# A change to a kernel

A Trainium2 kernel in raw Bass. Each change is traced through the code before it is run; then its result is given, and at the end why.

## The inputs

From the reference program:

~~~python
kernel_name = 'mk_vit_tower_cls_d1_tok_img768_r4_6757f8'
~~~

The reference program's inputs, by name, type and shape:

~~~text
x: float32 [64, 3, 96, 96]
cls_tok: float32 [1, 1, 192]
L0_tok_W: float32 [192, 768]
L0_tok_b: float32 [192]
L0_tok_pos: float32 [1, 36, 192]
L0_attn_time_maa_x: float32 [1, 1, 192]
L0_attn_time_maa_w: float32 [1, 1, 192]
L0_attn_time_maa_k: float32 [1, 1, 192]
L0_attn_time_maa_v: float32 [1, 1, 192]
L0_attn_time_maa_r: float32 [1, 1, 192]
L0_attn_time_maa_g: float32 [1, 1, 192]
L0_attn_maa_w1: float32 [192, 160]
L0_attn_maa_w2: float32 [5, 32, 192]
L0_attn_time_decay: float32 [1, 1, 192]
L0_attn_decay_w1: float32 [192, 64]
L0_attn_decay_w2: float32 [64, 192]
L0_attn_lucid_temp: float32 [1, 12, 1, 1]
L0_attn_Wr: float32 [192, 192]
L0_attn_Wk: float32 [192, 192]
L0_attn_Wv: float32 [192, 192]
L0_attn_Wg: float32 [192, 192]
L0_attn_Wo: float32 [192, 192]
L0_attn_ln_w: float32 [192]
L0_attn_ln_b: float32 [192]
L0_ffn_w_fc: float32 [768, 192]
L0_ffn_b_fc: float32 [768]
L0_ffn_w_proj: float32 [192, 768]
L0_ffn_b_proj: float32 [192]
L0_ffn_alpha_e: float32 [3]
L0_ffn_alpha_r: float32 [3]
~~~

## The kernel

This version passes the check below. Parts that the changes do not touch are left out, as marked.

~~~python
from contextlib import ExitStack
import numpy as np
import concourse.bass as bass
from concourse import mybir
from concourse.alu_op_type import AluOpType as ALU
F32 = mybir.dt.float32
U32 = mybir.dt.uint32
ACT = mybir.ActivationFunctionType
B, CH, IMG, PATCH, D = 64, 3, 96, 16, 192
HP = IMG // PATCH
NPT = HP * HP
T = NPT + 1
MID = T // 2
H, K = 12, 16
HD = D // 2
FK = CH * PATCH * PATCH // 128
NB = 8
NC = B // NB
TC = NB * T
PC = NB * NPT
PP = NB // 2
TP = 64
Q = HD // 32
NMIX, MR = 5, 32
DDEC = 64
HT = H * T
NSYS = 128
NG = B // 2 * H // NSYS
GR = 2 * NSYS
W = T + K
# ... lines 31 to 38 left out
V_TOKB, V_CLS, V_MAA, V_TD, V_LNW, V_LNB, V_PAR, V_POS = 0, 2, 4, 16, 18, 20, 22, 24
# ... lines 40 to 42 left out
def pieces(first, n):
    a = first % GR
    m = min(n, GR - a)
    return [(a, 0, m)] + ([(0, m, n - m)] if m < n else [])
def bands(m):
# ... lines 48 to 59 stand in the diff
    for k in range(T - 1):
        n = len(bands(T - 1 - k))
        out += [(k, "outer", b) for b in range(n)] + [(k, "subtract", b) for b in range(min(n, 2))]
        out += [(k + 1, "recip", 0)] + [(k, "subtract", b) for b in range(2, n)]
# ... lines 64 to 78 stand in the diff
    def add(self, key, read):
        self.index[key] = len(self.tasks)
        self.tasks.append(read)
    def slot(self, key):
        return self.index[key] % self.slots
# ... lines 84 to 88 left out
def vit_tower(nc, patches, chan, wtok, w1, w2a, w2b, dw1, dw2, wkvrg, wo, wfc, bfc, wproj, bproj, alphas,
# ... lines 90 to 94 left out
    with ctx:
        def sem(name):
            return ctx.enter_context(nc.semaphore(name))
        def sb(name, shape, dt=F32, where=ctx):
            return where.enter_context(nc.sbuf_tensor(name, shape, dt))
# ... lines 100 to 110 left out
        tri_s = sb("tri_s", [128, T], U32)
# ... lines 112 to 119 left out
        sysm = sb("sysm", [NSYS, 2, 2, T, W])
        nrm = sb("nrm", [NSYS, 2, T])
        rdiag = sb("rdiag", [NSYS, 2, 2, T])
        outer = sb("outer", [NSYS, 2880])
        outer_b = sb("outer_b", [NSYS, 2 * (T - 1) * K])
# ... lines 125 to 154 left out
        at = sa("at", [128, PP, HT])
# ... lines 156 to 191 left out
        bank = [ctx.enter_context(nc.psum_tensor(f"bank{i}", [128, 1024], F32)) for i in range(4)]
# ... lines 193 to 196 left out
        pat_loaded, h_ready, h_spilled = sem("pat_loaded"), sem("h_ready"), sem("h_spilled")
        xc_ready, sq_ready, rstd_log, rstd_ready = sem("xc_ready"), sem("sq_ready"), sem("rstd_log"), sem("rstd_ready")
        xn_ready, nbr_ready, dx_ready, xxx_ready = sem("xn_ready"), sem("nbr_ready"), sem("dx_ready"), sem("xxx_ready")
        m_ready, prod_ready, xs_ready = sem("m_ready"), sem("prod_ready"), sem("xs_ready")
        dect_ready, ew_ready, cs_ready = sem("dect_ready"), sem("ew_ready"), sem("cs_ready")
        cdiff_ready, clip_ready, e_ready = sem("cdiff_ready"), sem("clip_ready"), sem("e_ready")
        k_ready, r_ready, v_ready = sem("k_ready"), sem("r_ready"), sem("v_ready")
        th_ready, gate_ready, gate_spilled = sem("th_ready"), sem("gate_ready"), sem("gate_spilled")
        decayed_ready, f_ready = sem("decayed_ready"), sem("f_ready")
        at_ready, at_spilled = sem("at_ready"), sem("at_spilled")
# ... lines 207 to 214 stand in the diff
        c1_made, c2_made = sem("c1_made"), sem("c2_made")
        y_ready, yT_ready, yc_ready, sqc_ready, rsc_log, rsc_ready = (sem("y_ready"), sem("yT_ready"), sem("yc_ready"),
                                                                      sem("sqc_ready"), sem("rsc_log"), sem("rsc_ready"))
        yn_ready, affine_ready, z_ready = sem("yn_ready"), sem("affine_ready"), sem("z_ready")
        h1_ready, hc_ready, sq2_ready, rs2_log, rs2_ready = (sem("h1_ready"), sem("hc_ready"), sem("sq2_ready"),
                                                             sem("rs2_log"), sem("rs2_ready"))
# ... lines 221 to 233 stand in the diff
            return next((g for g in range(NG) if group_chunk(g) == c3), None)
        def mix_count(c, n):
            return NMIX * c + n + 1
        def heads_count(c, p, q):
            return Q * (PP * c + p) + q + 1
        ring1, ring2, aux = Ring(1), Ring(2), Ring(2)
        for i in range(NC + 2):
            c1, c2, c3 = iteration(i)
# ... lines 242 to 254 left out
            if c3 is not None:
                for p in range(PP):
                    for q in range(Q):
                        aux.add(("heads", c3, p, q), (at_ready, heads_count(c3, p, q)))
                g = completed(c3)
                if g is not None:
# ... lines 261 to 270 stand in the diff
                    ringc2.add(("wo", d2), (h1_ready, d2 + 1))
                if d3 is not None:
                    ringc2.add(("fc", d3, 0), (hact_ready, FC // 2 * d3 + 1))
# ... lines 274 to 281 left out
                if d2 is not None:
                    ringc2.add(("lvar", d2), (rs2_log, d2 + 1))
                if d3 is not None:
                    ringc2.add(("fc", d3, 2), (hact_ready, FC // 2 * d3 + 3))
                if d1 is not None:
# ... lines 287 to 311 stand in the diff
            eng.wait_ge(aux_made, aux.made(("heads", NC - 1, PP - 1, Q - 1)))
            eng.wait_ge(decayed_ready, 4 * NC)
            eng.wait_ge(at_ready, Q * PP * NC)
            eng.wait_ge(r_ready, NC)
            eng.wait_ge(e_ready, 4 * NC)
            eng.wait_ge(clip_ready, 2 * NC)
            eng.wait_ge(gate_ready, NC)
            eng.wait_ge(h_spilled, 16 * NC)
            eng.wait_ge(gate_spilled, 16 * NC)
# ... lines 321 to 327 left out
        def _(sp):
# ... lines 329 to 336 left out
            for i in range(NC + 2):
                c1, c2, c3 = iteration(i)
# ... lines 339 to 347 left out
                if c3 is not None:
                    sp.wait_ge(at_ready, Q * PP * (c3 + 1))
                    for b2 in range(2):
                        sp.dma_start(at_dram[c3, b2], at[TP * b2:TP * b2 + T, :, :].rearrange("p a t -> p (a t)")
                                     ).then_inc(at_spilled, 16)
            phase_a_over(sp)
            for dst, src in ((wfc_s[:, :, :], wfc), (wpr_s[:, :, :], wproj), (bfc_s[:, :], bfc), (bpr_s[:, :], bproj),
# ... lines 355 to 362 stand in the diff
                        for b2 in range(2):
                            sp.dma_start(atc[TP * b2:TP * b2 + T, :, 0:HT],
                                         at_dram[d1, b2].rearrange("p (a t) -> p a t", a=PP)).then_inc(at_loaded, 16)
# ... lines 366 to 377 left out
        def _(pe):
# ... lines 379 to 382 left out
            r1 = pair_of(0)
# ... lines 384 to 486 left out
            for i in range(NC + 2):
                c1, c2, c3 = iteration(i)
# ... lines 489 to 551 left out
            def solution(g):
                for j in range(NTV // 2):
                    o = c1slot(("solution", g, j))
                    if j == 0:
                        pe.wait_ge(xpose_ready, g + 1)
                    for n in range(8):
                        last = nc.tensor.transpose(o[:, n // 4, 128 * (n % 4):128 * (n % 4 + 1)],
                                                   xpose[:, 8 * j + n, :, :].rearrange("p b t -> p (b t)"), ident_s[:, :])
                    last.then_inc(c1_made, 1)
            def apply_a(c):
# ... lines 562 to 564 left out
                for p in range(PP):
                    for b2 in range(2):
                        rows = slice(TP * b2, TP * b2 + T)
# ... lines 568 to 606 left out
            def ffn_out(c):
                o = c2slot(("proj", c))
                pe.wait_ge(hact_ready, FC // 2 * (c + 1))
                for n, t0, nt in tokens(c):
                    dst = o[0:nt, n // 2, D * (n % 2):D * (n % 2 + 1)]
                    for f in range(FC):
                        mm(dst, hact[:, f, t0:t0 + nt], wpr_s[:, f, :], f == 0, False)
                    for half in range(2):
# ... lines 615 to 624 stand in the diff
                    if d3 is not None:
                        ffn_in(d3, 0)
# ... lines 627 to 643 left out
        def _(act):
            r1, a = pair_of(0), nc.scalar.activation
# ... lines 646 to 704 left out
            def decay_factors(c, e):
# ... lines 706 to 709 left out
                src, scale = ((ew, 1.0), (ew, -1.0), (cs, -1.0), (cs, 1.0))[e]
# ... lines 711 to 721 left out
            def copy_r(c):
# ... lines 723 to 725 left out
                for par in range(2):
                    last = nc.scalar.activation(rpar[:, par], slot2(("r", c))[0:HD, :, 0:TC], ACT.Copy,
                                                scale=chan_s[:, V_PAR + par:V_PAR + par + 1])
                last.then_inc(r_ready, 1)
            def copy_matrices(c, p):
                first = H * (PP * c + p)
# ... lines 732 to 765 left out
            def prepare(g):
                act.wait_ge(prep_dve, 6 * g + 1)
                a(nrm[:, :, :], nrm[:, :, :], ACT.Sqrt).then_inc(prep_act, 1)
                act.wait_ge(prep_dve, 6 * g + 4)
                act.wait_ge(temp_ready, 1)
                a(sysm[:, g % 2, :, :, 0:T], sysm[:, g % 2, :, :, 0:T], ACT.Exp, scale=temp[:, g:g + 1]).then_inc(prep_act, 1)
            def solution_out(g):
                wait_solved(act, g)
                if g > 0:
                    act.wait_ge(c1_made, ringc1.made(("solution", g - 1, NTV // 2 - 1)))
                else:
                    act.wait_ge(c_memset, 1)
                for b2 in range(2):
                    last = nc.scalar.copy(xpose[:, :, b2, 0:T], sysm[:, g % 2, b2, :, T:W].rearrange("p t k -> p k t"))
                last.then_inc(xpose_ready, 1)
            def solution_in(g):
                for j in range(NTV // 2):
                    act.wait_ge(c1_made, ringc1.made(("solution", g, j)))
                    for n in range(2):
                        k0 = 8 * j + 4 * n
                        last = nc.scalar.copy(pv[:, g, :, k0:k0 + 4].rearrange("p s k -> p k s"),
                                              pair_of(1)[:, n, :].rearrange("p (k s) -> p k s", k=4))
# ... lines 788 to 800 stand in the diff
                    copy_matrices(c3, 1)
                if c1 is not None:
# ... lines 803 to 820 left out
                g = None if c3 is None else completed(c3)
                if g is not None and g < 2:
                    fill(g)
# ... lines 824 to 830 stand in the diff
                if c > 0:
                    act.wait_ge(c1_made, ringc1.made(("yT", c - 1)))
                nc.scalar.copy(ysb[:, :, :].rearrange("p (n m) d -> p n (m d)", n=2), c1p[:, :, 0:2 * D]
                               ).then_inc(y_ready, 1)
            def copy_yT(c):
                act.wait_ge(c1_made, ringc1.made(("yT", c)))
# ... lines 837 to 866 left out
            def inverse_std_h(c):
# ... lines 868 to 874 left out
                a(rs2[:, :], rs2[:, :], ACT.Exp, scale=-0.5).then_inc(rs2_ready, 1)
            def gelu(c, j):
# ... lines 877 to 881 left out
                for n in range(2):
                    f = 2 * j + n
# ... lines 884 to 895 stand in the diff
                    if d1 is not None:
                        copy_yT(d1)
                    if d2 is not None:
                        square_h(d2)
# ... lines 900 to 911 left out
        def _(pool):
            tt = nc.gpsimd.tensor_tensor
# ... lines 914 to 925 left out
            def mixed(c, n):
                pool.wait_ge(prod_ready, mix_count(c, n))
                slot = (NMIX * c + n) % 2
# ... lines 929 to 958 left out
            def decayed(c, e):
                pool.wait_ge(e_ready, 4 * c + e + 1)
                if e == 0:
                    pool.wait_ge(k_ready, c + 1)
                    pool.wait_ge(r_ready, c + 1)
                    if c > 0:
                        pool.wait_ge(aux_made, aux.made(("heads", c - 1, PP - 1, Q - 1)))
                f = ex[:, e % 2]
                if e % 2 == 0:
                    f2 = f.unsqueeze(1).broadcast_to([HD, 2, 2, TC])
                    last = tt(re[:, e // 2], rpar[:, :, :, :], f2, ALU.mult)
# ... lines 970 to 1017 stand in the diff
            nc.gpsimd.memset(ones_s[:, :], 1.0).then_inc(c_memset, 1)
            def gated(c):
                pool.wait_ge(affine_ready, c + 1)
                pool.wait_ge(gate_loaded, 16 * (c + 1))
# ... lines 1022 to 1033 stand in the diff
            r1 = pair_of(0)
            def slot2(key):
                return pair_of(1 + ring2.slot(key))
# ... lines 1037 to 1039 left out
            for half in range(2):
                ts(posb[:, half, :], chan_s[:, V_POS + NPT * half:V_POS + NPT * (half + 1)],
                   chan_s[:, V_TOKB + half:V_TOKB + half + 1], None, ALU.add).then_inc(prep_done, 1)
# ... lines 1043 to 1086 left out
            def product(c, n):
                key, m = ("mix", c, n), MIXES[n]
                dve.wait_ge(ring2_made, ring2.made(key))
                count = mix_count(c, n)
# ... lines 1091 to 1105 left out
            def clip(c):
                for n, x in enumerate((ew, cs)):
                    dve.wait_ge(cdiff_ready, 3 * c + 2 + n)
                    ts(x[:, :, :], x[:, :, :], -60.0, 60.0, ALU.max, ALU.min).then_inc(clip_ready, 1)
            def gated(c):
# ... lines 1111 to 1126 stand in the diff
            def prepare(g):
                m = sysm[:, g % 2, :, :, 0:T]
                n0 = 6 * g
                dve.wait_ge(sys_filled, NFILL * (g + 1))
                ts(nrm[:, :, :], diagonal(g), 1e-24, None, ALU.max).then_inc(prep_dve, 1)
                dve.wait_ge(prep_act, 2 * g + 1)
                nc.vector.reciprocal(nrm[:, :, :], nrm[:, :, :]).then_inc(prep_dve, 1)
                dve.wait_ge(prep_dve, n0 + 2)
                rows = nrm[:, :, :].unsqueeze(3).broadcast_to([NSYS, 2, T, T])
                cols = nrm[:, :, :].unsqueeze(2).broadcast_to([NSYS, 2, T, T])
                tt(m, m, rows, ALU.mult).then_inc(prep_dve, 1)
                dve.wait_ge(prep_dve, n0 + 3)
                tt(m, m, cols, ALU.mult).then_inc(prep_dve, 1)
                dve.wait_ge(prep_act, 2 * g + 2)
                ts(m, m, float(np.exp(-20.0)), float(np.exp(20.0)), ALU.max, ALU.min).then_inc(prep_dve, 1)
                dve.wait_ge(prep_dve, n0 + 5)
# ... lines 1143 to 1201 stand in the diff
                    embedded(c1)
                    if c1 == 0:
                        dve.wait_ge(w_loaded, 16 * 12)
                        ts(wo_s[:, :, :], wo_s[:, :, :], 0.5, None, ALU.mult).then_inc(prep_done, 1)
                        dve.wait_ge(temp_act, 3)
                        ts(lucid_s[:, :], lucid_s[:, :], 0.0, None, ALU.max).then_inc(prep_done, 1)
                        dve.wait_ge(prep_done, 4)
                        tt(temp[:, :], lucid_s[:, :], tmp3[:, 0, :], ALU.add).then_inc(temp_ready, 1)
# ... lines 1210 to 1255 stand in the diff
            tt(aij[:, :], alph_s[:, 0:1], alph_s[:, 1:2], ALU.mult).then_inc(prep_done, 1)
            dve.wait_ge(prep_done, 5)
            ts(adin[:, :], din_s[:, :], aij[:, 0:1], None, ALU.mult).then_inc(ffn_prep, 1)
# ... lines 1259 to 1262 left out
            tt(wpr_s[:, 0:2, :], wpr_s[:, 0:2, :], c1p[:, :, 0:D], ALU.mult).then_inc(ffn_prep, 1)
# ... lines 1264 to 1269 left out
            def centre_y(c):
                dve.wait_ge(c1_made, ringc1.made(("gmean", c)))
                if c > 0:
                    dve.wait_ge(z_ready, c)
                dve.wait_ge(yT_ready, c + 1)
                tt(yc[:, :, :], yT[:, :, :], c1p[0:HD, :, 0:TC], ALU.subtract).then_inc(yc_ready, 1)
            def normalise_y(c):
                dve.wait_ge(rsc_ready, c + 1)
                tt(yc[:, :, :], yc[:, :, :], rsc[:, :, :], ALU.mult).then_inc(yn_ready, 1)
            def residual(c):
                dve.wait_ge(c2_made, ringc2.made(("wo", c)))
                dve.wait_ge(hin_loaded, 16 * (c + 1))
                if c > 1:
                    dve.wait_ge(c2_made, ringc2.made(("proj", c - 2)))
                tt(h1[:, c % 2], hin[:, :, :], c2p[ringc2.slot(("wo", c))][0:HD, :, 0:TC], ALU.add).then_inc(h1_ready, 1)
            def centre_h(c):
                dve.wait_ge(c2_made, ringc2.made(("lmean", c)))
                if c > 0:
                    dve.wait_ge(sq2_ready, c)
                dve.wait_ge(h1_ready, c + 1)
                tt(hc[:, :, :], h1[:, c % 2], c2p[ringc2.slot(("lmean", c))][0:HD, 0:1, 0:TC].broadcast_to([HD, 2, TC]),
                   ALU.subtract).then_inc(hc_ready, 1)
            def normalise_h(c):
                dve.wait_ge(rs2_ready, c + 1)
                if c > 1:
                    dve.wait_ge(c2_made, ringc2.made(("fc", c - 2, FC // 2 - 1)))
                tt(hn[:, c % 2], hc[:, :, :], rs2[:, :].unsqueeze(1).broadcast_to([HD, 2, TC]), ALU.mult
                   ).then_inc(hn_ready, 1)
            def copy_out(c):
                dve.wait_ge(c2_made, ringc2.made(("proj", c)))
                if c > 0:
                    dve.wait_ge(out_stored, 16 * 3 * c)
                src = c2p[ringc2.slot(("proj", c))]
# ... lines 1303 to 1338 stand in the diff
    a = {k: np.asarray(v) for k, v in inputs.items()}
    def halves(v):
        v = v.reshape(v.shape[:-1] + (2, HD))
        return np.moveaxis(v, -1, 0)
    def rows(w):
# ... lines 1344 to 1351 left out
    heads = np.arange(HD) // K
# ... lines 1353 to 1383 left out
~~~

## The check

Each version is built for the chip and then run in the instruction-level simulator with its race detector on. The run must end, and the outputs must be finite and agree with the reference within bounds. A version can fail by a data race, a semaphore race, a deadlock, NaN or inf, wrong values, a read of memory that it has not written, or a refusal by the build. The simulator fills memory that was never written with NaN and refuses most reads of bytes that still belong to an earlier tile. The race detector takes semaphore waits and drains, with what follows from them, as order. Queue order serves between TensorE's matmuls and transposes, except in the row-tile case below; on another engine it does not order a compute instruction's write after an earlier compute instruction's read, whatever the distance. It also counts as data races, when nothing orders them, two engines on one PSUM bank and 32-partition quadrant, reads included; two matmuls from different row tiles of one tiling mode into one bank and quadrant; and two Pool instructions in which different Q7 cores both read or both write the same 16 partitions, the cores being counted from each operand's start partition. A wait on an engine's compute instruction covers its earlier compute instructions. Most reads of SBUF or PSUM bytes last written under another tensor's name are refused, padding included.

## Change 1, to the kernel above

~~~diff
--- before.py
+++ after.py
@@ -48,12 +48,14 @@
     n = 3 if m >= 24 else 2 if m >= 10 else 1
     cuts = [m * j // n for j in range(n + 1)]
     return list(zip(cuts[:-1], cuts[1:]))
-def cuts(n, work):
-    total, done, out = sum(work), 0, [0]
+def cuts(shares, work):
+    total, done, share, out = sum(work), 0, 0, [0]
+    ends = [sum(shares[:n + 1]) * total / sum(shares) for n in range(len(shares))]
     for i, w in enumerate(work):
         done += w
-        while len(out) <= n and done * n >= total * len(out):
+        while len(out) <= len(shares) and done >= ends[len(out) - 1] - w / 2:
             out.append(i + 1)
+    out[-1:] = [len(work)] if len(out) == len(shares) + 1 else [out[-1]] + [len(work)] * (len(shares) + 1 - len(out))
     return out
 def pivot_steps():
     out = [(0, "recip", 0), (0, "scale", 0)]
@@ -64,15 +66,25 @@
         if k + 1 < T - 1:
             out += [(k + 1, "scale", 0)]
     return out
-STEPS = pivot_steps()
-STEP_AT = {step: n for n, step in enumerate(STEPS)}
-def step_work(k, kind, band):
+DVE_COLS = (8, 8, 8)
+def back_steps():
+    return [(T, "rows", 0)] + [(k, kind, 0) for k in range(T - 1, 0, -1) for kind in ("back_outer", "back_subtract")]
+def dve_work(g, k, kind, band):
+    c = DVE_COLS[g]
     if kind in ("recip", "scale"):
         return 100
+    if kind == "rows":
+        return 70 + 2 * T * c
+    if kind in ("back_outer", "back_subtract"):
+        return 120 + 2 * k * c
     r0, r1 = bands(T - 1 - k)[band]
-    return 70 + 2 * (r1 - r0) * (W - k - 1 - r0)
-STEP_WORK = [step_work(*step) for step in STEPS]
-BACK_WORK = [k for k in range(T - 1, 0, -1)]
+    return 70 + 2 * (r1 - r0) * (T + c - k - 1 - r0)
+DVE_STEPS = [pivot_steps() + (back_steps() if c else []) for c in DVE_COLS]
+STEP_AT = [{step: n for n, step in enumerate(steps)} for steps in DVE_STEPS]
+DVE_WORK = [[dve_work(g, *step) for step in steps] for g, steps in enumerate(DVE_STEPS)]
+POOL_STEPS = [(k, kind, 0) for k in range(T - 1) for kind in ("outer", "subtract")] + back_steps()
+POOL_WORK = [200 + (T if kind == "rows" else T - 1 - k if kind in ("outer", "subtract") else k) * 36
+             for k, kind, _ in POOL_STEPS]
 class Ring:
     def __init__(self, slots):
         self.slots, self.tasks, self.index = slots, [], {}
@@ -207,8 +219,8 @@
         ring1_made, ring2_made, aux_made = sem("ring1_made"), sem("ring2_made"), sem("aux_made")
         sys_filled = sem("sys_filled")
         prep_dve, prep_act = sem("prep_dve"), sem("prep_act")
-        elim_step = sem("elim_step")
-        back_step = sem("back_step")
+        dve_step = sem("dve_step")
+        pool_step = sem("pool_step")
         xpose_ready, pv_ready = sem("xpose_ready"), sem("pv_ready")
         ffnw_loaded, c_memset, ffn_made, ffn_prep = sem("ffnw_loaded"), sem("c_memset"), sem("ffn_made"), sem("ffn_prep")
         at_loaded, gate_loaded, hin_loaded = sem("at_loaded"), sem("gate_loaded"), sem("hin_loaded")
@@ -221,13 +233,44 @@
         hn_ready, hact_ready, osb_ready, out_stored = sem("hn_ready"), sem("hact_ready"), sem("osb_ready"), sem("out_stored")
         NTG, NTV = -(-T // 4), K // 4
         NFILL = NTG + NTV
-        SLOTS = 12
-        SOLVE_AT = {0: (5, 3 * SLOTS, 3 * SLOTS), 1: (8, 2 * SLOTS, 5 * SLOTS // 2)}
-        SEGMENTS = ((0, 2), (2, 5), (5, 8))
-        def c_iterations(segment):
-            first, end = SEGMENTS[segment]
-            for j in range(first, end + 2):
-                yield tuple(j - d if first <= j - d < end else None for d in range(3))
+        DVE_SHARES = ((4,) + 4 * (4,) + (3,) + 3 * (4,) + (3, 4, 3, 4) + 3 * (4,) + (3, 4) + 3 * (4,) + (30,), 21 * (6,))
+        SLOTS, POOL_SLOTS, C_SLOTS = 21, 7, 7
+        DVE_PLACES = ((5 * SLOTS, 8 * SLOTS - 1), (8 * SLOTS, 11 * SLOTS), (11 * SLOTS, 15 * SLOTS - 6))
+        POOL_PACE, POOL_LAG = (4500, 12000), 1
+        def dve_plan():
+            plan = {}
+            for g, (first, end) in enumerate(DVE_PLACES):
+                c = cuts([DVE_SHARES[place >= SLOTS * (NC + 2)][place % SLOTS] for place in range(first, end)], DVE_WORK[g])
+                for n in range(end - first):
+                    plan.setdefault(first + n, []).append((g, c[n], c[n + 1]))
+            return plan
+        def pool_plan(plan):
+            given = {(g, n): place for place, parts in plan.items() for g, n0, n1 in parts for n in range(n0, n1)}
+            todo = [(g, n) for g in range(NG) if DVE_COLS[g] < K for n in range(len(POOL_STEPS))]
+            out, place = {}, 0
+            while todo:
+                work = 0
+                while todo and work < POOL_PACE[place >= POOL_SLOTS * (NC + 2)]:
+                    g, n = todo[0]
+                    k, kind, _ = POOL_STEPS[n]
+                    needed = {"outer": (k, "scale", 0), "rows": (T - 1, "recip", 0)}.get(kind)
+                    if needed and given[g, STEP_AT[g][needed]] * POOL_SLOTS > (place - POOL_LAG) * SLOTS:
+                        break
+                    parts = out.setdefault(place, [])
+                    if parts and parts[-1][0] == g:
+                        parts[-1] = (g, parts[-1][1], n + 1)
+                    else:
+                        parts.append((g, n, n + 1))
+                    work += POOL_WORK[n]
+                    todo.pop(0)
+                place += 1
+            return out
+        dve_parts = dve_plan()
+        pool_parts = pool_plan(dve_parts)
+        def c_iteration(j):
+            return tuple(j - d if 0 <= j - d < NC else None for d in range(3))
+        def group_needed(c):
+            return next((g for g in range(NG) if NSYS * g // (H * PP) == c), None)
         def iteration(i):
             return (i if i < NC else None, i - 1 if 0 <= i - 1 < NC else None, i - 2 if 0 <= i - 2 < NC else None)
         def completed(c3):
@@ -261,10 +304,12 @@
                     for j in range(NFILL):
                         aux.add(("fill", g, j), (sys_filled, NFILL * g + j + 1))
         ringc1, ringc2 = Ring(1), Ring(3)
-        for seg in range(len(SEGMENTS)):
-            for j in range(NTV // 2):
-                ringc1.add(("solution", seg, j), (pv_ready, NTV // 2 * seg + j + 1))
-            for d1, d2, d3 in c_iterations(seg):
+        for i in range(NC + 2):
+                d1, d2, d3 = c_iteration(i)
+                g = None if d1 is None else group_needed(d1)
+                if g is not None:
+                    for j in range(NTV // 2):
+                        ringc1.add(("solution", g, j), (pv_ready, NTV // 2 * g + j + 1))
                 if d1 is not None:
                     ringc1.add(("y", d1), (y_ready, d1 + 1))
                 if d2 is not None:
@@ -287,25 +332,16 @@
                     ringc1.add(("gvar", d1), (rsc_log, d1 + 1))
                 if d3 is not None:
                     ringc2.add(("proj", d3), (osb_ready, d3 + 1))
-        elim_at = {}
-        count = 0
-        for g in range(NG):
-            elim_at[g, "start"] = count
-            count += len(STEPS) + 1
-            elim_at[g, "scaled"] = count
-            if g == NG - 1:
-                count += 2 * (T - 1)
-                elim_at[g, "solved"] = count
-        back_at = {g: 2 * (T - 1) * (g + 1) for g in range(NG - 1)}
+        dve_at = [sum(len(steps) for steps in DVE_STEPS[:g]) for g in range(NG + 1)]
+        pool_at = [sum(len(POOL_STEPS) for c in DVE_COLS[:g] if c < K) for g in range(NG + 1)]
         def wait_free(eng, ring, key):
             read = ring.before(key)
             if read is not None:
                 eng.wait_ge(*read)
         def wait_solved(eng, g):
-            if g < NG - 1:
-                eng.wait_ge(back_step, back_at[g])
-            else:
-                eng.wait_ge(elim_step, elim_at[g, "solved"])
+            eng.wait_ge(dve_step, dve_at[g + 1])
+            if DVE_COLS[g] < K:
+                eng.wait_ge(pool_step, pool_at[g + 1])
         def phase_a_over(eng):
             eng.wait_ge(ring1_made, len(ring1.tasks))
             eng.wait_ge(ring2_made, len(ring2.tasks))
@@ -355,8 +391,8 @@
                              (alph_s[:, :], alphas), (din_s[:, :], din), (hout_s[:, :], hout)):
                 sp.dma_start(dst, src).then_inc(ffnw_loaded, 16)
             sp.wait_ge(c_memset, 1)
-            for seg in range(len(SEGMENTS)):
-                for d1, d2, d3 in c_iterations(seg):
+            for i in range(NC + 2):
+                    d1, d2, d3 = c_iteration(i)
                     if d1 is not None:
                         if d1 > 0:
                             sp.wait_ge(c1_made, ringc1.made(("y", d1 - 1)))
@@ -615,10 +651,11 @@
                         mm(dst[:, HD * half:HD * (half + 1)], h1[:, c % 2, half, t0:t0 + nt], ident_s[0:HD, 0:HD], False, False)
                     last = mm(dst, ones_s[:, 0:nt], bpr_s[:, :], False, True)
                 last.then_inc(c2_made, 1)
-            for seg in range(len(SEGMENTS)):
-                solution(seg)
-                for d1, d2, d3 in c_iterations(seg):
+            for i in range(NC + 2):
+                    d1, d2, d3 = c_iteration(i)
                     if d1 is not None:
+                        if group_needed(d1) is not None:
+                            solution(group_needed(d1))
                         apply_a(d1)
                     if d2 is not None:
                         attention_out(d2)
@@ -788,13 +825,13 @@
                     last.then_inc(pv_ready, 1)
             for i in range(NC + 2):
                 c1, c2, c3 = iteration(i)
+                for g in range(NG - 1):
+                    if i == DVE_PLACES[g][0] // SLOTS:
+                        prepare(g)
                 if c3 is not None:
                     copy_matrices(c3, 0)
                 if c1 is not None:
                     square(c1)
-                for g in range(NG - 1):
-                    if i == SOLVE_AT[g][0]:
-                        prepare(g)
                 if c2 is not None:
                     decay_tanh(c2)
                 if c3 is not None:
@@ -824,7 +861,6 @@
             phase_a_over(act)
             solution_out(0)
             fill(2)
-            prepare(2)
             c1p, c2p = pair_of(1), (pair_of(0), pair_of(2), pair_of(3))
             def copy_y(c):
                 act.wait_ge(c1_made, ringc1.made(("y", c)))
@@ -884,12 +920,16 @@
                     last = a(hact[:, f, :], c2p[ringc2.slot(("fc", c, j))][:, n, 0:TC], ACT.Gelu_apprx_tanh,
                              bias=bfc_s[:, f:f + 1])
                 last.then_inc(hact_ready, 1)
-            for seg in range(len(SEGMENTS)):
-                if seg > 0:
-                    solution_out(seg)
-                solution_in(seg)
-                for d1, d2, d3 in c_iterations(seg):
+            for i in range(NC + 2):
+                    d1, d2, d3 = c_iteration(i)
+                    if NC + 2 + i == DVE_PLACES[2][0] // SLOTS:
+                        prepare(2)
                     if d1 is not None:
+                        g = group_needed(d1)
+                        if g is not None:
+                            if g > 0:
+                                solution_out(g)
+                            solution_in(g)
                         copy_y(d1)
                     if d3 is not None:
                         gelu(d3, 0)
@@ -970,48 +1010,59 @@
                 else:
                     last = tt(ke[:, e // 2, :, 0:TC], kp[:, :, 0:TC], f, ALU.mult)
                 last.then_inc(decayed_ready, 1)
-            def back_substitute(g, k_from, k_to):
-                m = sysm[:, g % 2]
-                step = 2 * (T - 1) * g + 2 * (T - 1 - k_from)
-                if k_from == T - 1:
-                    pool.wait_ge(elim_step, elim_at[g, "scaled"])
-                for k in range(k_from, k_to, -1):
-                    if step > 0:
-                        pool.wait_ge(back_step, step)
-                    o = outer_b[:, 0:2 * k * K].rearrange("p (b i c) -> p b i c", b=2, c=K)
-                    u = m[:, :, k, 0:k].unsqueeze(3).broadcast_to([NSYS, 2, k, K])
-                    x = m[:, :, k, T:W].unsqueeze(2).broadcast_to([NSYS, 2, k, K])
-                    tt(o, u, x, ALU.mult).then_inc(back_step, 1)
-                    pool.wait_ge(back_step, step + 1)
-                    v = m[:, :, 0:k, T:W]
-                    tt(v, v, o, ALU.subtract).then_inc(back_step, 1)
-                    step += 2
-            def back_part(g, part, n):
-                b = cuts(n, BACK_WORK)
-                back_substitute(g, T - 1 - b[part], T - 1 - b[part + 1])
-            def back_0(i, slot):
-                if i == 8:
-                    back_part(0, slot, 12)
+            def pool_solve(g, first, end):
+                c = DVE_COLS[g]
+                if c == K:
+                    return
+                m, n0 = sysm[:, g % 2], pool_at[g]
+                for n in range(first, end):
+                    k, kind, _ = POOL_STEPS[n]
+                    if kind == "outer":
+                        pool.wait_ge(dve_step, dve_at[g] + STEP_AT[g][k, "scale", 0] + 1)
+                    if n0 + n > 0:
+                        pool.wait_ge(pool_step, n0 + n)
+                    v, rows = m[:, :, :, T + c:W], slice(k + 1, T) if kind in ("outer", "subtract") else slice(0, k)
+                    if kind == "rows":
+                        pool.wait_ge(dve_step, dve_at[g] + STEP_AT[g][T - 1, "recip", 0] + 1)
+                        tt(v, v, rdiag[:, g % 2].unsqueeze(3).broadcast_to([NSYS, 2, T, K - c]), ALU.mult
+                           ).then_inc(pool_step, 1)
+                        continue
+                    count = rows.stop - rows.start
+                    o = outer_b[:, 0:2 * count * (K - c)].rearrange("p (b i c) -> p b i c", b=2, c=K - c)
+                    if kind in ("outer", "back_outer"):
+                        u = m[:, :, rows, k] if kind == "outer" else m[:, :, k, rows]
+                        tt(o, u.unsqueeze(3).broadcast_to([NSYS, 2, count, K - c]),
+                           v[:, :, k].unsqueeze(2).broadcast_to([NSYS, 2, count, K - c]), ALU.mult).then_inc(pool_step, 1)
+                    else:
+                        tt(v[:, :, rows], v[:, :, rows], o, ALU.subtract).then_inc(pool_step, 1)
+            def solve(i, slot):
+                for part in pool_parts.get(POOL_SLOTS * i + slot, ()):
+                    pool_solve(*part)
             for i in range(NC + 2):
                 c1, c2, c3 = iteration(i)
                 if c2 is not None:
                     mixed(c2, 0)
                     mixed(c2, 1)
-                    back_0(i, 0)
+                solve(i, 0)
+                solve(i, 1)
+                if c2 is not None:
                     mixed(c2, 2)
-                    back_0(i, 1)
+                solve(i, 2)
                 if c1 is not None:
                     neighbours(c1)
                 if c2 is not None:
                     mixed(c2, 3)
-                    back_0(i, 2)
+                solve(i, 3)
+                if c2 is not None:
                     decay_sums(c2)
+                solve(i, 4)
+                if c2 is not None:
                     mixed(c2, 4)
-                    back_0(i, 3)
+                solve(i, 5)
+                if c2 is not None:
                     for e in range(4):
                         decayed(c2, e)
-            for part in range(4, 12):
-                back_part(0, part, 12)
+                solve(i, 6)
             phase_a_over(pool)
             nc.gpsimd.memset(xpose[:, :, :, :], 0.0)
             nc.gpsimd.memset(atc[:, :, :], 0.0)
@@ -1022,12 +1073,13 @@
                 if c > 1:
                     pool.wait_ge(c2_made, ringc2.made(("wo", c - 2)))
                 tt(z[:, c % 2], yc[:, :, :], gin[:, :, :], ALU.mult).then_inc(z_ready, 1)
-            for seg in range(len(SEGMENTS)):
-                for n, (d1, _, _) in enumerate(c_iterations(seg)):
-                    if seg == 0:
-                        back_part(1, n, 4)
-                    if d1 is not None:
-                        gated(d1)
+            for i in range(NC + 2):
+                for slot in range(POOL_SLOTS // 2):
+                    solve(NC + 2 + i, slot)
+                if c_iteration(i)[0] is not None:
+                    gated(i)
+                for slot in range(POOL_SLOTS // 2, POOL_SLOTS):
+                    solve(NC + 2 + i, slot)
         @block.vector
         def _(dve):
             tt, ts, stt = nc.vector.tensor_tensor, nc.vector.tensor_scalar, nc.vector.scalar_tensor_tensor
@@ -1111,16 +1163,18 @@
                 dve.wait_ge(th_ready, c + 1)
                 stt(out=gate[:, :, :], in0=th[:, :, :], scalar=1.0, in1=slot2(("g", c))[0:HD, :, 0:TC], op0=ALU.add,
                     op1=ALU.mult).then_inc(gate_ready, 1)
-            def backward_half(c, p):
+            def backward_half(i, c, p, slot):
                 for q in range(Q):
-                    key = ("heads", c, p, q)
-                    dve.wait_ge(f_ready, heads_count(c, p, q))
-                    s = aux.slot(key)
-                    nc.vector.copy_predicated(
-                        at[:, p, :].rearrange("p (a h t) -> p a h t", a=2, t=T)[:, :, 2 * q:2 * q + 2, :],
-                        tri_s[:, :].unsqueeze(1).unsqueeze(1).broadcast_to([128, 2, 2, T]),
-                        bank[3][:, 512 * s + 8 * T:512 * s + 12 * T].rearrange("p (a h t) -> p a h t", a=2, t=T)
-                        ).then_inc(at_ready, 1)
+                    if c is not None:
+                        key = ("heads", c, p, q)
+                        dve.wait_ge(f_ready, heads_count(c, p, q))
+                        s = aux.slot(key)
+                        nc.vector.copy_predicated(
+                            at[:, p, :].rearrange("p (a h t) -> p a h t", a=2, t=T)[:, :, 2 * q:2 * q + 2, :],
+                            tri_s[:, :].unsqueeze(1).unsqueeze(1).broadcast_to([128, 2, 2, T]),
+                            bank[3][:, 512 * s + 8 * T:512 * s + 12 * T].rearrange("p (a h t) -> p a h t", a=2, t=T)
+                            ).then_inc(at_ready, 1)
+                    solve(i, slot + q)
             def diagonal(g):
                 flat = sysm[:, g % 2].rearrange("p b i j -> p b (i j)")
                 return flat[:, :, 0:(T - 1) * (W + 1) + 1:W + 1]
@@ -1143,59 +1197,52 @@
                 ts(diagonal(g), diagonal(g), 1.0, None, ALU.add).then_inc(prep_dve, 1)
                 dve.wait_ge(prep_dve, n0 + 6)
             def eliminate(g, first, end):
-                m, rd, n0 = sysm[:, g % 2], rdiag[:, g % 2], elim_at[g, "start"]
-                for k, kind, band in STEPS[first:end]:
+                m, rd, n0, c = sysm[:, g % 2], rdiag[:, g % 2], dve_at[g], DVE_COLS[g]
+                at, v = STEP_AT[g], m[:, :, :, T:T + c]
+                def after(k, kind, band=0):
+                    dve.wait_ge(dve_step, n0 + at[k, kind, band] + 1)
+                for k, kind, band in DVE_STEPS[g][first:end]:
                     rest = T - 1 - k
                     if kind == "recip":
                         if k > 0:
-                            dve.wait_ge(elim_step, n0 + STEP_AT[k - 1, "subtract", 0] + 1)
-                        nc.vector.reciprocal(rd[:, :, k:k + 1], m[:, :, k, k:k + 1]).then_inc(elim_step, 1)
-                        continue
-                    if kind == "scale":
-                        dve.wait_ge(elim_step, n0 + STEP_AT[k, "recip", 0] + 1)
+                            after(k - 1, "subtract")
+                        nc.vector.reciprocal(rd[:, :, k:k + 1], m[:, :, k, k:k + 1]).then_inc(dve_step, 1)
+                    elif kind == "scale":
+                        after(k, "recip")
                         tt(m[:, :, k + 1:T, k], m[:, :, k, k + 1:T], rd[:, :, k:k + 1].broadcast_to([NSYS, 2, rest]),
-                           ALU.mult).then_inc(elim_step, 1)
-                        continue
-                    used = sum(2 * (b1 - b0) * (W - k - 1 - b0) for b0, b1 in bands(rest)[:band])
-                    r0, r1_ = bands(rest)[band]
-                    rows, cols = r1_ - r0, W - (k + 1 + r0)
-                    o = outer[:, used:used + 2 * rows * cols].rearrange("p (b i j) -> p b i j", b=2, j=cols)
-                    if kind == "outer":
-                        dve.wait_ge(elim_step, n0 + STEP_AT[k, "scale", 0] + 1)
-                        tt(o, m[:, :, k + 1 + r0:k + 1 + r1_, k].unsqueeze(3).broadcast_to([NSYS, 2, rows, cols]),
-                           m[:, :, k, k + 1 + r0:W].unsqueeze(2).broadcast_to([NSYS, 2, rows, cols]), ALU.mult
-                           ).then_inc(elim_step, 1)
+                           ALU.mult).then_inc(dve_step, 1)
+                    elif kind == "rows":
+                        after(T - 1, "recip")
+                        tt(v, v, rd.unsqueeze(3).broadcast_to([NSYS, 2, T, c]), ALU.mult).then_inc(dve_step, 1)
+                    elif kind in ("back_outer", "back_subtract"):
+                        o = outer[:, 0:2 * k * c].rearrange("p (b i c) -> p b i c", b=2, c=c)
+                        if kind == "back_outer":
+                            after(*((k + 1, "back_subtract") if k < T - 1 else (T, "rows")))
+                            tt(o, m[:, :, k, 0:k].unsqueeze(3).broadcast_to([NSYS, 2, k, c]),
+                               v[:, :, k].unsqueeze(2).broadcast_to([NSYS, 2, k, c]), ALU.mult).then_inc(dve_step, 1)
+                        else:
+                            after(k, "back_outer")
+                            tt(v[:, :, 0:k], v[:, :, 0:k], o, ALU.subtract).then_inc(dve_step, 1)
                     else:
-                        dve.wait_ge(elim_step, n0 + STEP_AT[k, "outer", band] + 1)
-                        a_ = m[:, :, k + 1 + r0:k + 1 + r1_, k + 1 + r0:W]
-                        tt(a_, a_, o, ALU.subtract).then_inc(elim_step, 1)
-            def scale_rows(g):
-                v = sysm[:, g % 2, :, :, T:W]
-                dve.wait_ge(elim_step, elim_at[g, "scaled"] - 1)
-                tt(v, v, rdiag[:, g % 2].unsqueeze(3).broadcast_to([NSYS, 2, T, K]), ALU.mult).then_inc(elim_step, 1)
-            def back_substitute(g, k_from, k_to):
-                m = sysm[:, g % 2]
-                n = elim_at[g, "scaled"] + 2 * (T - 1 - k_from)
-                for k in range(k_from, k_to, -1):
-                    dve.wait_ge(elim_step, n)
-                    o = outer[:, 0:2 * k * K].rearrange("p (b i c) -> p b i c", b=2, c=K)
-                    u = m[:, :, k, 0:k].unsqueeze(3).broadcast_to([NSYS, 2, k, K])
-                    x = m[:, :, k, T:W].unsqueeze(2).broadcast_to([NSYS, 2, k, K])
-                    tt(o, u, x, ALU.mult).then_inc(elim_step, 1)
-                    dve.wait_ge(elim_step, n + 1)
-                    v = m[:, :, 0:k, T:W]
-                    tt(v, v, o, ALU.subtract).then_inc(elim_step, 1)
-                    n += 2
+                        end_ = T + c
+                        used = sum(2 * (b1 - b0) * (end_ - k - 1 - b0) for b0, b1 in bands(rest)[:band])
+                        r0, r1_ = bands(rest)[band]
+                        rows, cols = r1_ - r0, end_ - (k + 1 + r0)
+                        o = outer[:, used:used + 2 * rows * cols].rearrange("p (b i j) -> p b i j", b=2, j=cols)
+                        if kind == "outer":
+                            after(k, "scale")
+                            tt(o, m[:, :, k + 1 + r0:k + 1 + r1_, k].unsqueeze(3).broadcast_to([NSYS, 2, rows, cols]),
+                               m[:, :, k, k + 1 + r0:end_].unsqueeze(2).broadcast_to([NSYS, 2, rows, cols]), ALU.mult
+                               ).then_inc(dve_step, 1)
+                        else:
+                            after(k, "outer", band)
+                            a_ = m[:, :, k + 1 + r0:k + 1 + r1_, k + 1 + r0:end_]
+                            tt(a_, a_, o, ALU.subtract).then_inc(dve_step, 1)
             def solve(i, slot):
-                for g, (i0, n_parts, total) in SOLVE_AT.items():
-                    part = SLOTS * (i - i0) + slot
-                    if 0 <= part < n_parts:
-                        if part == 0:
-                            prepare(g)
-                        b = cuts(total, STEP_WORK)
-                        eliminate(g, b[part], b[part + 1])
-                        if part == total - 1:
-                            scale_rows(g)
+                for g, first, end in dve_parts.get(SLOTS * i + slot, ()):
+                    if first == 0:
+                        prepare(g)
+                    eliminate(g, first, end)
             for i in range(NC + 2):
                 c1, c2, c3 = iteration(i)
                 if c1 is not None:
@@ -1210,46 +1257,36 @@
                 if c2 is not None:
                     product(c2, 0)
                     product(c2, 1)
-                if c3 is not None:
-                    backward_half(c3, 0)
+                solve(i, 0)
+                backward_half(i, c3, 0, 1)
                 if c1 is not None:
                     centre(c1)
-                solve(i, 0)
+                solve(i, 4)
                 if c2 is not None:
                     product(c2, 2)
-                solve(i, 1)
-                if c3 is not None:
-                    backward_half(c3, 1)
-                solve(i, 2)
+                solve(i, 5)
+                backward_half(i, c3, 1, 6)
                 if c1 is not None:
                     normalised(c1)
-                solve(i, 3)
+                solve(i, 9)
                 if c2 is not None:
                     product(c2, 3)
-                solve(i, 4)
+                solve(i, 10)
                 if c1 is not None:
                     difference(c1)
-                solve(i, 5)
+                solve(i, 11)
                 if c2 is not None:
                     scan(c2)
-                solve(i, 6)
-                if c3 is not None:
-                    backward_half(c3, 2)
-                solve(i, 7)
+                solve(i, 12)
+                backward_half(i, c3, 2, 13)
                 if c2 is not None:
                     gated(c2)
                     product(c2, 4)
-                solve(i, 8)
+                solve(i, 16)
                 if c2 is not None:
                     clip(c2)
-                solve(i, 9)
-                if c3 is not None:
-                    backward_half(c3, 3)
-                solve(i, 10)
-                solve(i, 11)
-            rest = cuts(SOLVE_AT[1][2], STEP_WORK)[SOLVE_AT[1][1]]
-            eliminate(1, rest, len(STEPS))
-            scale_rows(1)
+                backward_half(i, c3, 3, 17)
+                solve(i, 20)
             c1p, c2p = pair_of(1), (pair_of(0), pair_of(2), pair_of(3))
             phase_a_over(dve)
             dve.wait_ge(ffnw_loaded, 16 * 7)
@@ -1303,36 +1340,29 @@
                 for n, _, nt in tokens(c):
                     last = nc.vector.tensor_copy(osb[0:nt, n, :], src[0:nt, n // 2, D * (n % 2):D * (n % 2 + 1)])
                 last.then_inc(osb_ready, 1)
-            prepare(NG - 1)
-            def last_group(seg, slot):
-                if seg == 0:
-                    b = cuts(4 * 6, STEP_WORK)
-                    eliminate(NG - 1, b[slot], b[slot + 1])
-                    if slot == 4 * 6 - 1:
-                        scale_rows(NG - 1)
-                elif seg == 1:
-                    b = cuts(5 * 6, BACK_WORK)
-                    back_substitute(NG - 1, T - 1 - b[slot], T - 1 - b[slot + 1])
-            for seg in range(len(SEGMENTS)):
-                for n, (d1, d2, d3) in enumerate(c_iterations(seg)):
-                    last_group(seg, 6 * n)
-                    if d2 is not None:
-                        residual(d2)
-                    last_group(seg, 6 * n + 1)
-                    if d2 is not None:
-                        centre_h(d2)
-                    last_group(seg, 6 * n + 2)
-                    if d1 is not None:
-                        centre_y(d1)
-                    last_group(seg, 6 * n + 3)
-                    if d2 is not None:
-                        normalise_h(d2)
-                    last_group(seg, 6 * n + 4)
-                    if d1 is not None:
-                        normalise_y(d1)
-                    last_group(seg, 6 * n + 5)
-                    if d3 is not None:
-                        copy_out(d3)
+            for i in range(NC + 2):
+                d1, d2, d3 = c_iteration(i)
+                def steps(slot):
+                    for n in range(SLOTS * slot // 6, SLOTS * (slot + 1) // 6):
+                        solve(NC + 2 + i, n)
+                steps(0)
+                if d2 is not None:
+                    residual(d2)
+                steps(1)
+                if d2 is not None:
+                    centre_h(d2)
+                steps(2)
+                if d1 is not None:
+                    centre_y(d1)
+                steps(3)
+                if d2 is not None:
+                    normalise_h(d2)
+                steps(4)
+                if d1 is not None:
+                    normalise_y(d1)
+                steps(5)
+                if d3 is not None:
+                    copy_out(d3)
 def kernel(**inputs):
     import concourse.bacc as bacc
     from concourse.bass_utils import run_bass_kernel_spmd as run
~~~

### Trace

1. Hunks in order.
 - `cuts` takes shares.
 - New tables: `DVE_COLS=(8,8,8)`, `DVE_STEPS`, `STEP_AT[g]`, `POOL_STEPS`.
 - `elim_step`/`back_step` become `dve_step`/`pool_step`; `dve_plan` and `pool_plan` place the steps.
 - The c1 ring, SP, PE and ACT phase-C loops run unsegmented, `c_iteration(0..9)`.
 - `wait_solved` waits on both semaphores.
 - ACT `prepare` moves to the top of an iteration, group 2's into phase C.
 - Pool: `pool_solve` handles columns T+8:W of `sysm` through `outer_b`.
 - DVE: `eliminate` covers columns T:T+8 and back substitution through `outer`; `backward_half` has solve slots inside.

2. Constants: T=37, K=16, W=53, NC=8, NG=3, Q=3. Phase A has DVE places 0..209 and pool places 0..69. `DVE_PLACES` is (105,167), (168,231), (231,309). `DVE_SHARES[0]` has 22 entries, so the 30 is never indexed by `place % SLOTS`. That shifts balance only.

3. Can `cuts` give an empty first part, so that `prepare(g)` runs twice? Every append is `i + 1` >= 1, so only part one has `first == 0`. The last entry is forced to `len(work)`, so no step is dropped.

4. Arithmetic. DVE `scale` stores L in column k below the diagonal; later subtracts write only columns >= k+1. Pool `outer` takes `m[:, :, rows, k]` times its own row k, the same elimination on the other 8 columns. `rows` multiplies by `rdiag`; `back_outer` uses `m[:, :, k, rows]`, i.e. L[k,i], as the old code did. Columns 37..44 and 45..52 are disjoint and together make `T:W`.

5. Pool hazards. `outer_b` is rewritten each k; `pool.wait_ge(pool_step, n0 + n)` before every step orders it after the preceding subtract and orders v's updates. L column k is covered by the wait on `STEP_AT[g][k,"scale",0] + 1`; k=35 has a scale step because 35 < T-1. The `rows` step waits for recip 36. Back steps read L columns finished before that recip and inherit the order through `pool_step`.

6. DVE hazards. Does `outer` get overwritten while a late band subtract still reads it? `after(k, "scale")` waits on a step listed after all subtracts of k-1. `back_outer` k=36 waits on `rows`, later ones on the previous `back_subtract`. Scale k needs row k and column k, both in band 0 of k-1; bands 1 and 2 write columns beyond k, so the recip wait suffices. The next group's first `outer` write waits on its own scale 0, which covers the old group's last read. Largest back use is 2·36·8=576 of 2880.

7. Reuse of `sysm[:,0]` and `rdiag[:,0]` by group 2. ACT `solution_out(0)` waits both semaphores through `wait_solved`, then runs `fill(2)`; DVE `prepare(2)` waits `sys_filled`. Pool's group-0 reads therefore precede the refill and the new recip. `fill`'s body is left out and unchanged.

8. ACT against DVE in phase A. At i=5 ACT `prepare(0)` waits `prep_dve` 1. DVE reaches it at `solve(5, 0)`, after `embedded` and two products but before `backward_half` and `centre`. ACT's `copy_matrices(c3,0)` and `square(c1)` now follow `prepare`, matching: `square` needs `centre`'s output, which comes later on DVE. The products preceded `backward_half` and `centre` in the passing order too, so they cannot need those two ACT tasks. Group 1 at i=8 is alike.

9. Pool against DVE in phase A. Pool place p waits only on DVE places <= 3(p-1). Slot 1 needs DVE slot 0, after products 0 and 1, whose pool consumers 0 and 1 precede slot 1 on Pool. Slot 2 needs DVE slot 3, within `backward_half(.,0,1)`; that uses `decayed` from the iteration before. Slot 3 needs slot 6, yet `mixed(c2,3)` before it already needs `product(c2,3)`, after DVE slot 9. Slot 4 needs slot 9, also past. Slot 5 needs slot 12, and `mixed(c2,4)` has required slot 15. Slot 6 needs slot 15, and `decayed` follows `clip`, after slot 16. No cycle among the printed lines.

10. Could phase C deadlock? PE runs `solution(g)` at c=0, 2, 5 (128//48=2, 256//48=5), and Pool's `gated(c)` waits on the y that follows. Pool must finish group 0 by place 72, group 1 by 86, group 2 by 107. Pool work per group is 62352 + 1532 + 62352 = 126236.
 - Group 0 starts at place 36 (105 <= 3·35) and is limited by DVE. Recip 36 falls near DVE place 150, forward ends near pool place 53, and the back part at roughly 5050 a place ends near 66.
 - Group 1 starts about 67. DVE's forward part ends near 218, allowing rows at 74; at 12000 a place the end is near 79, before 86.
 - Group 2: DVE forward ends near 231+57=288, rows at about 97, end near 103, before 107.
 The margins of 4 to 7 places exceed the estimating error.

11. Phase C waits at Pool slots 0..2: slot 2 needs DVE slot 3, after `residual(i-1)`, which needs PE past `solution` and `apply_a(i)`. At i=2 and i=5 the needed group has ended by 79 and 103, before places 86 and 107. Slots 3..6 follow `gated(i)`, for which DVE has already passed `normalise_y(i)`, beyond slot 16. DVE group 1 ends at place 230 (i=0), group 2 at 308 (i=4), both before ACT's `solution_out` at i=2 and i=5.

12. ACT `prepare(2)`: 231//21=11, so i=1, and DVE's `steps(0)` of i=1 starts at 231. Each side's i=0 work is self-contained between them. `steps` covers 0,3,7,10,14,17,21 without gaps.

13. Is a segment drain missed? Ring c1 adds the solutions before ("y", d1), and PE, ACT use that order; a one-slot ring makes y wait for `pv_ready`. `xpose` reuse waits on the previous solution's `c1_made`. The remaining waits are by c, and segments of three chunks already had the full three-stage overlap. `apply_a`'s own wait lines are left out, but the ring wait covers `pv`.

14. Build: operands stay SBUF fp32, partition plus three dims, partitions from 0. The local `at` in `eliminate` shadows only there; `backward_half` still sees the tensor. `C_SLOTS` is unused. No buffers are added.

15. Weighing: no fault was found. The riskiest new access is Pool reading L columns of a matrix DVE is still eliminating; the `dve_step` wait on scale k closes it, and disjoint columns close the writes. Residual risk lies in the Pool plan's deadlock margins and unprinted PE order. The forecast is a pass.

Verdict before the run: it passes the check (chance of passing: 84 in 100).

### Result

The version passed the check.

## Why change 1 passed

A near version deadlocked:

~~~text
DeadlockException: Deadlock detected!
simulate(): machine quiescent with 23 timeline(s) still parked — deadlock:
  Core 0: PL waits for an instruction of its own.
  Core 0: PL is stuck at I-5648 (TensorTensor, kernel.py:1007): pool_step (Sem144) is 159 and must be >= 203. PL I-5648 (TensorTensor, kernel.py:1007) would add 1, but PL is stuck at it; 231 more instructions would add to it.
  Core 0: DVE is stuck at I-8072 (EventSemaphore, just before kernel.py:1296): c2_made (Sem155) is 0 and must be >= 1. PE I-2624 (Matmult, kernel.py:390) would add 1, but comes 3 instructions after I-2621, where PE is stuck; 55 more instructions would add to it.
[cut]
~~~

From that version to this one (the hunks that bear on the fault; 8 others are left out):

~~~diff
--- before.py
+++ after.py
@@ -232,13 +234,38 @@
         NTG, NTV = -(-T // 4), K // 4
         NFILL = NTG + NTV
-        SLOTS, POOL_SLOTS = 12, 4
-        DVE_PLACES = ((60, 92), (96, 132), (132, 180))
-        POOL_PLACES = ((22, 34), (34, 47), (47, 58))
-        def solve_parts(g, places, at, work):
-            first, end = places[g]
-            if not first <= at < end:
-                return None
-            c = cuts(end - first, work)
-            return c[at - first], c[at - first + 1]
+        DVE_SHARES = ((4,) + 4 * (4,) + (3,) + 3 * (4,) + (3, 4, 3, 4) + 3 * (4,) + (3, 4) + 3 * (4,) + (30,), 21 * (6,))
+        SLOTS, POOL_SLOTS, C_SLOTS = 21, 7, 7
+        DVE_PLACES = ((5 * SLOTS, 8 * SLOTS - 1), (8 * SLOTS, 11 * SLOTS), (11 * SLOTS, 15 * SLOTS - 6))
+        POOL_PACE, POOL_LAG = (4500, 12000), 1
+        def dve_plan():
+            plan = {}
+            for g, (first, end) in enumerate(DVE_PLACES):
+                c = cuts([DVE_SHARES[place >= SLOTS * (NC + 2)][place % SLOTS] for place in range(first, end)], DVE_WORK[g])
+                for n in range(end - first):
+                    plan.setdefault(first + n, []).append((g, c[n], c[n + 1]))
+            return plan
+        def pool_plan(plan):
+            given = {(g, n): place for place, parts in plan.items() for g, n0, n1 in parts for n in range(n0, n1)}
+            todo = [(g, n) for g in range(NG) if DVE_COLS[g] < K for n in range(len(POOL_STEPS))]
+            out, place = {}, 0
+            while todo:
+                work = 0
+                while todo and work < POOL_PACE[place >= POOL_SLOTS * (NC + 2)]:
+                    g, n = todo[0]
+                    k, kind, _ = POOL_STEPS[n]
+                    needed = {"outer": (k, "scale", 0), "rows": (T - 1, "recip", 0)}.get(kind)
+                    if needed and given[g, STEP_AT[g][needed]] * POOL_SLOTS > (place - POOL_LAG) * SLOTS:
+                        break
+                    parts = out.setdefault(place, [])
+                    if parts and parts[-1][0] == g:
+                        parts[-1] = (g, parts[-1][1], n + 1)
+                    else:
+                        parts.append((g, n, n + 1))
+                    work += POOL_WORK[n]
+                    todo.pop(0)
+                place += 1
+            return out
+        dve_parts = dve_plan()
+        pool_parts = pool_plan(dve_parts)
         def c_iteration(j):
             return tuple(j - d if 0 <= j - d < NC else None for d in range(3))
@@ -1019,17 +1044,24 @@
                     mixed(c2, 0)
                     mixed(c2, 1)
-                    solve(i, 0)
+                solve(i, 0)
+                solve(i, 1)
+                if c2 is not None:
                     mixed(c2, 2)
-                    solve(i, 1)
+                solve(i, 2)
                 if c1 is not None:
                     neighbours(c1)
                 if c2 is not None:
                     mixed(c2, 3)
-                    solve(i, 2)
+                solve(i, 3)
+                if c2 is not None:
                     decay_sums(c2)
+                solve(i, 4)
+                if c2 is not None:
                     mixed(c2, 4)
-                    solve(i, 3)
+                solve(i, 5)
+                if c2 is not None:
                     for e in range(4):
                         decayed(c2, e)
+                solve(i, 6)
             phase_a_over(pool)
             nc.gpsimd.memset(xpose[:, :, :, :], 0.0)
~~~

The easiest place to break is Pool's own chain. Before each solve step, `pool_solve` waits with `pool.wait_ge(pool_step, n0 + n)`, and only Pool increments `pool_step`. If a planned place is never visited, Pool waits for itself. The rule comes from the code and the message.

The near version kept `solve(i, 0)` to `solve(i, 3)` under `if c2 is not None`. At i=9, c2 is None, so places 36 to 39 were never emitted, although group 1 owned `(34, 47)`. Group 0 gives 145 steps. The near version's `POOL_WORK` is not printed, so the split is read from the message: 159 is 145+14, so places 34 and 35 held steps 0 to 13, and 203 is 145+58, so place 40 starts at step 58. The skipped places held the 44 steps from 14 to 57. The rest of the message agrees: 159, the stuck step and 231 more make 391, which is 44 short of the 435 steps of three groups. DVE's wait on `c2_made` is likely downstream.

The passing version calls all seven `solve(i, slot)` outside the guard. Its plan still uses i=9 (places 63 to 69) for the end of group 0 and the start of group 1, by estimate. The test against `(place - POOL_LAG) * SLOTS` in `pool_plan` puts each Pool wait on `dve_step` behind its DVE step.

On a chip. No chip run of this version is shown, and a pass in the simulator leaves that open.

The trace in hindsight. The forecast was right. Steps 9 to 11 decided it: they close the cross-engine cycles and the group deadlines. Step 6 has one false statement: scale k needs "row k and column k, both in band 0 of k-1". Scale reads only row k and writes column k, and band 0 does not hold all of that column: for k=1 it holds rows 1 to 12 of 36. The recip wait still suffices. Step 3 shows that `cuts` drops no step and step 12 that DVE visits every phase C slot, but no step checks that Pool visits every place at i=9, where c2 is None; the near version failed there. Step 10 rests on estimates and step 8's `square` on left-out lines; the pass settles both doubts for the simulator.

To carry over. When work is spread over numbered places of a pipelined loop, check that every place is emitted in the fill and drain iterations too. A call left under a stage guard skips steps that a later cumulative wait on the same engine counts.
